# A change to a kernel

A Trainium2 kernel in raw Bass. Each change is traced through the code before it is run; then its result is given, and at the end why.

## The inputs

From the reference program:

~~~python
kernel_name = 'mk_early_fusion_d1_tok_img512_r4_da2f59'
~~~

The reference program's inputs, by name, type and shape:

~~~text
x: float32 [128, 3, 196, 196]
txt: float32 [128, 128, 128]
L0_tok_W: float32 [128, 588]
L0_tok_b: float32 [128]
L0_tok_token: float32 [1, 128]
L0_tok_pos: float32 [197, 128]
L0_attn_Wk: float32 [128, 32]
L0_attn_bk: float32 [32]
L0_attn_Wq: float32 [128, 32]
L0_attn_bq: float32 [32]
L0_attn_Wv: float32 [128, 128]
L0_attn_bv: float32 [128]
L0_attn_set_weights: float32 [4]
L0_attn_pos_freqs: float32 [8]
L0_attn_Wg: float32 [128, 128]
L0_attn_bg: float32 [128]
L0_attn_pos_weight: float32 [1]
L0_attn_Wo: float32 [128, 128]
L0_attn_bo: float32 [128]
L0_ffn_gate_w: float32 [64, 128]
L0_ffn_w1: float32 [64, 128, 64]
L0_ffn_w3: float32 [64, 128, 64]
L0_ffn_w2: float32 [64, 64, 128]
L0_ffn_sw1: float32 [128, 128]
L0_ffn_sw3: float32 [128, 128]
L0_ffn_sw2: float32 [128, 128]
~~~

## The kernel

This version passes the check below. Parts that the changes do not touch are left out, as marked.

~~~python
from contextlib import ExitStack
import numpy as np
import concourse.bass as bass
from concourse import mybir
F32 = mybir.dt.float32
BF16 = mybir.dt.bfloat16
I32 = mybir.dt.int32
U32 = mybir.dt.uint32
ALU = mybir.AluOpType
ACT = mybir.ActivationFunctionType
AX = mybir.AxisListType
B, C, H, G = 128, 3, 196, 14
P = H // G
D = 128
NIMG = G * G + 1
NTXT = 128
L = NIMG + NTXT
# ... lines 18 to 20 left out
PAIRS = B // 2
TILE = 128
TILES = [(0, TILE), (TILE, NIMG - TILE), (NIMG, NTXT)]
NT = len(TILES)
T1 = TILES[1][1]
BELOW = [L - i * TILE for i in range(NT)]
BEGIN = [sum(BELOW[0:i]) for i in range(NT + 1)]
CP = C * P
XW = G * H
PATCHES = G * G
CHUNKS = [(0, 5), (5, 5), (10, 4)]
COPIES = 3
SHIFT = 5
KROWS = COPIES * CP
# ... lines 35 to 38 left out
SPARE = 4 * TILE
# ... lines 40 to 51 left out
for _n, _w in (("ident", 128), ("pos", L), ("tok", 2 * NT), ("sel", SETS), ("query", 1), ("key", 1), ("delta", 2), ("dpos", 1),
# ... lines 53 to 57 left out
def constants():
# ... lines 59 to 63 left out
    put("ident", np.eye(128))
# ... lines 65 to 68 left out
    q1 = np.arange(TILE, L)[None, :]
    m1 = p + TILE <= q1
    q2 = np.arange(2 * TILE, L)[None, :]
    m2 = (p + NIMG <= q2) & (p + NIMG >= 2 * TILE)
    mask = np.concatenate([m0, m1, m2], 1).astype(np.float32)
    n = np.concatenate([invn[:, i * TILE:L] for i in range(NT)], 1)
# ... lines 75 to 80 left out
    put("delta", np.concatenate([-0.5 * query, -0.5 * ~query], 1))
    put("dpos", np.pi / 2 * (p < PLANES))
    put("absent", np.concatenate([2.0 * E * (p >= nt) for _ in range(2) for _, nt in TILES], 1))
    put("dump", TOKENS + p + TILE * np.arange(4)[None, :])
    put("empty", TOKENS + (8 * p + np.arange(8)[None, :]) % SPARE)
    return t
BEHIND = 2
class Pair:
    def __init__(self, c):
        self.c = c
    def back(self, n):
        return Pair(self.c - n)
    @property
    def u(self):
        return self.c % 2
    @property
    def x(self):
        return self.c % 4
    def runs(self, more=0):
        return 0 <= self.c < PAIRS + more
    def count(self):
        return self.c + 1
    def uses(self, of):
        return self.c // of + 1
LATER = tuple(range(8, PAIRS, 11))[0:5]
def later(pair):
# ... lines 107 to 112 stand in the diff
def wait(eng, sem, pair, back):
    q = pair.back(back)
    if q.runs():
        eng.wait_ge(sem, q.count())
def wait_dma(eng, sems, pair, each, back=0):
    q = pair.back(back)
    if q.runs():
        n = len(sems)
        eng.wait_ge(sems[q.c % n], q.uses(n) * (16 * each))
class Experts:
    def __init__(self, j, m):
        self.j, self.m = j, m
    def number(self):
        return self.j * 4 + self.m
    def next(self):
        return Experts(self.j, self.m + 1)
    @property
    def u(self):
        return self.m % 2
    @property
    def load(self):
        return self.m % 4
    def fixed(self):
        return isinstance(self.j, int)
def expert_pairs(eng, body):
    for n in range(E // 2):
        body(Experts(n // 4, n % 4))
def wait_expert(eng, sem, pair, back=0, each=1):
    n = pair.number() + (1 - back)
    if not pair.fixed() or n > 0:
        eng.wait_ge(sem, n * each)
def is_first(pair):
    return pair.fixed() and pair.number() == 0
def is_last(pair):
    return pair.fixed() and pair.number() == E // 2 - 1
def program(nc, t, out, slots_d):
    ctx = ExitStack()
    with ctx:
# ... lines 151 to 160 left out
        ident = cst("ident")
        w_tok = sb("w_tok", [KROWS, SHIFT, D])
# ... lines 163 to 165 left out
        pos_t = sb("pos_t", [D, NIMG])
# ... lines 167 to 177 left out
        sw1 = sb("sw1", [D, D])
        sw3 = sb("sw3", [D, D])
# ... lines 180 to 192 left out
        img = sb("img", [128, 2 * XW + XW + 2 * 2 * SHIFT * PATCHES])
        raw = img[0:2 * CP, 0:2 * XW].rearrange("p (u w) -> p u w", u=2)
        cols = img[0:2 * CP, 2 * XW:3 * XW].rearrange("p (b t) -> p b t", b=P)
        xk = img[0:KROWS, 3 * XW:].rearrange("p (u s m t) -> p u s m t", u=2, s=2, m=SHIFT)
        h_t = sb("h_t", [D, 2, 2 * TILE])
# ... lines 198 to 221 left out
        x2_t = sb("x2_t", [D, 2, L])
# ... lines 223 to 227 left out
        both = sb("both", [128, 2 * NT + 1, E], BF16)
# ... lines 229 to 244 left out
        sl = sb("sl", [D, 2, L])
        su = sb("su", [D, 2, L])
# ... lines 247 to 252 left out
        x2_l = sb("x2_l", [D, len(LATER), 2, L])
        rows_l = sb("rows_l", [128, len(LATER) - 1, 2 * NT, D])
        def rows_of(i):
            if i < len(LATER) - 1:
# ... lines 257 to 259 left out
        def columns_of(pair):
            return x2_l[:, LATER.index(pair.c)] if later(pair) else x2_t
# ... lines 262 to 273 left out
        xe_t = part(2, 4 * TILE)
# ... lines 275 to 281 left out
        epd = part(4)
        esum = part(4)
        edif = part(4)
        epm = part(4)
        esame = part(4)
        eplace = sb("eplace", [128, 4])
        emate = sb("emate", [128, 4])
        ekept = sb("ekept", [128, 4])
        edump = sb("edump", [128, 4])
        emove = sb("emove", [128, 4])
        etokf = sb("etokf", [128, 2, 4])
        etok = sb("etok", [128, 4, 4], I32)
        ye = part(4, 4, D)
        ysum = part(4, 4, D)
        mate = sb("mate", [128, 4, 4, CAP])
        bank = ctx.enter_context(nc.psum_tensor("bank", [128, 8, 512], F32))
        s_const, s_wload, s_init, s_small = sem("s_const"), sem("s_wload"), sem("s_init"), sem("s_small")
        s_zero = sem("s_zero")
        l_rows, l_f1, l_f3, l_sl = sem("l_rows"), sem("l_f1"), sem("l_f3"), sem("l_sl")
        l_su, l_o, l_fin, l_store = sem("l_su"), sem("l_o"), sem("l_fin"), sem("l_store")
        s_late, s_wtok = sem("s_late"), sem("s_wtok")
        s_pre_v, s_pre_a, s_pre_p, s_pre_pe = sem("s_pre_v"), sem("s_pre_a"), sem("s_pre_p"), sem("s_pre_pe")
        s_setup, s_mask, s_wraw = sem("s_setup"), sem("s_mask"), sem("s_wraw")
        s_xin, s_txt, s_store = sems("s_xin"), sems("s_txt"), sems("s_store")
        s_scat = [sem(f"s_scat{x}") for x in range(4)]
        s_spread = [sems(f"s_spread{n}") for n in range(COPIES)]
# ... lines 308 to 314 stand in the diff
        enames = """e_tr e_xt e_z e_silu e_g e_y0 e_sel e_wd e_wm e_w e_cur e_ya e_yb e_comb e_sum
            e_rows e_prep e_psum e_same e_pm e_place e_mate e_mt e_kept e_move e_tok""".split()
        X = {n: sem(n) for n in enames}
        e_load = [sem(f"e_load{i}") for i in range(4)]
        e_add = sems("e_add")
        block = ctx.enter_context(nc.Block())
        N_W = 5
        N_SMALL = 4
        N_LATE = 4 + 2 + 6 + 3
        def first_columns(eng, n):
            b0, count = CHUNKS[n]
            return eng.tensor_copy(cols[:, b0:b0 + count, :], raw[:, 0, :].rearrange("p (t b) -> p b t", b=P)[:, b0:b0 + count, :])
        colr = lambda n: t[n].rearrange("(h o) -> h o", o=1)
        row = lambda n, w: t[n].rearrange("(o h) -> o h", o=1).to_broadcast([128, w])
        @block.sync
        def _(sp):
            def empty_slots(n):
                pieces = SLOTS // 1024
                if n == 0:
                    sp.wait_ge(s_pre_p, 3)
                if 0 <= n < pieces:
                    sp.dma_start(slots_d.rearrange("(n p i) r -> n p i r", p=128, i=8)[n], init_rows[:, :, :]).then_inc(s_init, 16)
                if n == pieces:
                    sp.dma_start(out[TOKENS:TOKENS + SPARE, :].rearrange("(i p) d -> p i d", p=128), init_rows[:, 0:4, 0:D])\
                        .then_inc(s_init, 16)
            def load(q):
# ... lines 341 to 350 left out
            def text(q):
                wait(sp, S["v_hb"], q, 2)
                txt = t["txt"][2 * q.c:2 * q.c + 2]
                sp.dma_start(h[:, q.u, :, 2, :], txt.rearrange("s p d -> p s d")).then_inc(s_txt[q.u], 16)
            def spread(q, n):
                b0, nb = CHUNKS[n]
                for i in range(2):
                    sp.dma_start(xk[n * CP:(n + 1) * CP, q.u, i, 0:nb, :], cols[i * CP:(i + 1) * CP, b0:b0 + nb, :])\
# ... lines 359 to 368 left out
            def store(q):
                sp.wait_ge(S["v_fin"], q.count())
# ... lines 371 to 374 left out
            def load_later():
                sp.wait_ge(s_init, 16 * (SLOTS // 1024 + 1))
                for i, c in enumerate(LATER):
# ... lines 378 to 380 left out
                    for x, (t0, _) in enumerate(TILES):
                        sp.dma_start(f[:, x], o[t0:t0 + TILE]).then_inc(l_rows, 16)
            def body(k):
                n3 = k.back(-3)
                n2 = k.back(-2)
                n1 = k.back(-1)
                p3 = k.back(3)
                if n1.runs():
                    if not first(n1):
# ... lines 390 to 398 left out
                if n2.runs():
                    if not first(n2):
                        spread_2(n2)
                    if not first(n2):
                        spread_1(n2)
                    if not first(n2):
# ... lines 405 to 411 left out
            sp.dma_start(pos_raw[:, 0, :], t["L0_tok_pos"][0:TILE, :]).then_inc(s_wload, 16)
            sp.dma_start(pos_raw[0:T1, 1, :], t["L0_tok_pos"][TILE:NIMG, :]).then_inc(s_wload, 16)
# ... lines 414 to 453 left out
        def _(pool):
# ... lines 455 to 469 left out
            def ready(q):
                if first(q):
# ... lines 472 to 482 left out
            def body(k):
                p4 = k.back(4)
                p8 = k.back(8)
# ... lines 486 to 499 left out
            pool.wait_ge(l_store, 16 * NT * len(LATER))
# ... lines 501 to 514 left out
        def _(act):
# ... lines 516 to 537 left out
            def late_loads():
# ... lines 539 to 543 left out
                for name, dst in (("L0_attn_Wv", wv), ("L0_attn_Wg", wg), ("L0_attn_Wo", wo), ("L0_ffn_sw1", sw1),
                                  ("L0_ffn_sw3", sw3), ("L0_ffn_sw2", sw2)):
# ... lines 546 to 554 left out
            for i in range(2):
                act.dma_start(xk[CP:2 * CP, 0, i, 0:count, :], cols[i * CP:(i + 1) * CP, b0:b0 + count, :]).then_inc(s_spread[1][0], 16)
# ... lines 557 to 567 left out
            def normal_2(z):
                act.wait_ge(S["v_nb"], z.back(-BEHIND).count())
                wait_dma(act, s_scat, z, 4 * NT, 4)
                m = z.back(-BEHIND)
# ... lines 572 to 587 left out
            def shared_silu(z):
                act.wait_ge(S["pe_f1a"], z.count())
                if later(z):
                    a.activation(sl[:, 0, 0:TILE], bank[:, 0, 0:TILE], ACT.Silu).then_inc(S["a_sl"], 1)
                else:
                    a.activation(sl[:, :, :], bank[:, 0:2, 0:L], ACT.Silu).then_inc(S["a_sl"], 1)
            def columns_1(k):
                act.wait_ge(S["pe_tx"], k.count())
                if first(k):
# ... lines 597 to 602 left out
            def angles(k):
                act.wait_ge(S["pe_k"], k.count())
                a.activation(ph_t[:, :], bank[:, 3, 0:L], ACT.Tanh, bias=bkq[:, :]).then_inc(S["a_th"], 1)
            def distance(k):
                act.wait_ge(S["a_th"], k.count())
# ... lines 608 to 621 left out
            def gate(k):
                act.wait_ge(S["pe_g"], k.count())
                wait(act, S["v_u"], k, 1)
                a.activation(gt[:, :, :], bank[:, 4:6, 0:L], ACT.Tanh, bias=bg_half[:, :], scale=0.5)\
                    .then_inc(S["a_g"], 1)
# ... lines 627 to 630 left out
            def body(k):
                n1 = k.back(-1)
                p1 = k.back(1)
                p2 = k.back(2)
                p3 = k.back(3)
                p4 = k.back(4)
# ... lines 637 to 641 left out
                if p2.runs():
                    weighted_halves(p2)
# ... lines 644 to 673 left out
            def store_later(i):
                act.wait_ge(l_fin, i + 1)
                c = LATER[i]
# ... lines 677 to 680 left out
            for i in range(len(LATER)):
                act.wait_ge(l_f1, i + 1)
                if i == 0:
                    act.wait_ge(S["v_fin"], PAIRS)
                else:
                    act.wait_ge(l_su, i)
                a.activation(sl[:, :, :], bank[:, 1:3, 0:L], ACT.Silu).then_inc(l_sl, 1)
                if i > 1:
                    store_later(i - 2)
            for i in range(len(LATER) - 2, len(LATER)):
# ... lines 691 to 694 left out
                a.activation(xe_t[:, q.u, :], bank[:, q.u, :], ACT.Copy).then_inc(X["e_xt"], 1)
                wait_expert(act, X["e_z"], q)
                wait_expert(act, X["e_g"], q, 2)
                a.activation(ae[:, q.u, :], bank[:, 2 + q.u, 0:CAP], ACT.Silu).then_inc(X["e_silu"], 1)
            expert_pairs(act, expert)
        @block.tensor
        def _(pe):
            mm = nc.tensor.matmul
            tr = nc.tensor.transpose
            pe.wait_ge(s_const, 16)
            pe.wait_ge(s_pre_v, 1)
            for m in range(SHIFT):
                ins = tr(bank[0:KROWS, (4, 6)[m // 4], (m % 4) * D:(m % 4 + 1) * D], w_pad[:, m, :], ident)
            ins.then_inc(s_pre_pe, 1)
            pe.wait_ge(s_wload, 16 * N_W)
            tr(bank[:, 0, 0:TILE], pos_raw[:, 0, :], ident)
            tr(bank[:, 0, TILE:NIMG], pos_raw[0:T1, 1, :], ident[0:T1, 0:T1])
            tr(bank[:, 1, 0:E], gate_raw[:, :], ident[0:E, 0:E]).then_inc(s_pre_pe, 1)
            def position_products():
                pe.wait_ge(s_pre_a, 3)
                mm(bank[:, 2, 0:L], feat[:, 0:TILE], feat[:, :], start=True, stop=True)
                mm(bank[:, 7, 0:L - TILE], feat[:, TILE:2 * TILE], feat[:, TILE:L], start=True, stop=False,
                   skip_group_check=True)
                mm(bank[:, 7, BELOW[1]:BELOW[1] + BELOW[2]], feat[:, NIMG:L], feat[:, 2 * TILE:L], start=False, stop=True,
                   skip_group_check=True).then_inc(s_pre_pe, 1)
            def token(k):
# ... lines 721 to 732 stand in the diff
                pe.wait_ge(S["v_v"], y.count())
                for s in range(2):
                    ins = mm(bank[:, 4 + s, 0:L], wg[:, :], x_t[:, s, :], start=True, stop=True)
                ins.then_inc(S["pe_g"], 1)
            def token_rows(k):
                pe.wait_ge(S["v_ht"], k.count())
                for s in range(2):
                    for i in range(2):
# ... lines 741 to 750 stand in the diff
                ins.then_inc(S["pe_o"], 1)
            def scores(y):
                pe.wait_ge(S["a_qs"], y.count())
                pe.wait_ge(S["v_w"], y.count())
                wait(pe, S["a_sl"], y, 2)
                for i, (t0, _) in enumerate(TILES):
                    for s in range(2):
                        r = slice(64 * s, 64 * s + 64)
                        b = (6, 1)[s]
                        at = 0 if i < 2 else BELOW[1]
                        dst = bank[:, b + (i > 0), at:at + BELOW[i]]
                        ins = mm(dst, kq[r, y.u, 0, t0:t0 + TILE], kq[r, y.u, 1, i * TILE:L], start=(i < 2), stop=(i != 1),
                                 skip_group_check=True)
                ins.then_inc(S["pe_sc"], 1)
            def counts(w):
                pe.wait_ge(S["v_bp"], w.count())
                flat = both[:, :, :].rearrange("p t e -> p (t e)")
                n = 2 * NT + 1
                mm(bank[:, 0, 0:n * E], below[:, :], flat, start=True, stop=False)
                halves = bank[:, 0, 0:2 * NT * E].rearrange("p (j i e) -> p j i e", i=2, e=E)
                mm(halves[:, :, 1, :], ones[:, :], both[:, 0:2 * NT, :].rearrange("p (j i) e -> p j i e", i=2)[:, :, 0, :],
                   start=False, stop=False)
                for j in range(NT):
                    c = 2 * j + 2
                    ins = mm(bank[:, 0, c * E:n * E], ones[:, :], two[:, j:j + 1, :].to_broadcast([128, n - c, E]),
                             start=False, stop=(j == NT - 1))
                ins.then_inc(S["pe_pf"], 1)
            def position_out(y, s):
                for i in range(NT):
                    ins = mm(bank[:, 6 + s, i * TILE:L], v[:, y.u, s, i, :], pos_a[:, BEGIN[i]:BEGIN[i + 1]],
                             start=(i == 0), stop=(i == NT - 1))
                ins.then_inc(S[f"pe_pa{s}"], 1)
            def position_out_0(y):
                wait(pe, S["a_lg"], y, 2)
                position_out(y, 0)
            def position_out_1(y):
                position_out(y, 1)
            def phase_out(y, s):
                flat = a_t[:, s].rearrange("p a l -> p (a l)")
                for i in range(NT):
                    ins = mm(bank[:, 6 + s, i * TILE:L], v[:, y.u, s, i, :], flat[:, BEGIN[i]:BEGIN[i + 1]],
                             start=(i == 0), stop=(i == NT - 1))
                ins.then_inc(S[f"pe_ta{s}"], 1)
            def phase_out_0(y):
                pe.wait_ge(S["v_ma"], y.count())
                phase_out(y, 0)
            def phase_out_1(y):
                phase_out(y, 1)
            def transpose_2(z):
                pe.wait_ge(S["a_x2"], z.count())
                wait(pe, S["a_xt"], z, -2)
                for s in range(2):
                    for i, (t0, nt) in enumerate(TILES):
# ... lines 804 to 832 stand in the diff
                if first(k):
                    pe.wait_ge(s_setup, 1)
                for s in range(2):
                    for i, (t0, nt) in enumerate(TILES):
                        ins = tr(bank[:, 1 + s, t0:t0 + nt], xh[0:nt, s * NT + i, :], ident[0:nt, 0:nt])
                ins.then_inc(S["pe_tx"], 1)
            def logit_rows(z):
                pe.wait_ge(S["a_lgt"], z.count())
                for i, (t0, _) in enumerate(TILES):
                    ins = tr(bank[:, 6, i * TILE:(i + 1) * TILE], lg_t[:, t0:t0 + TILE], ident)
                ins.then_inc(S["pe_lg"], 1)
            def project(y):
                pe.wait_ge(S["v_tot"], y.count())
                for s in range(2):
                    for i, (t0, _) in enumerate(TILES):
                        ins = mm(bank[:, s, i * D:(i + 1) * D], tot[:, s, t0:t0 + TILE], wo[:, :], start=True, stop=True)
                ins.then_inc(S["pe_wo"], 1)
            def values(k):
                pe.wait_ge(S["a_xt"], k.count())
                wait(pe, S["v_fin"], k, 3)
                for s in range(2):
                    for i, (t0, _) in enumerate(TILES):
                        ins = mm(bank[:, 4 + s, i * D:(i + 1) * D], x_t[:, s, t0:t0 + TILE], wv[:, :], start=True, stop=True)
                ins.then_inc(S["pe_v"], 1)
            def angles(k):
                wait(pe, S["a_h"], k, -1)
                for s in range(2):
                    ins = mm(bank[64 * s:64 * s + 64, 3, 0:L], wkq[:, :], x_t[:, s, :], start=True, stop=True)
                ins.then_inc(S["pe_k"], 1)
            def body(k):
                p1 = k.back(1)
                p2 = k.back(2)
                p3 = k.back(3)
                p4 = k.back(4)
                if p3.runs():
                    project(p3)
                if p4.runs():
                    logit_rows(p4)
# ... lines 871 to 888 stand in the diff
                    counts(p4)
                    shared_out(p4)
                if k.runs():
                    token_rows(k)
                if p1.runs():
                    transpose_1(p1)
                if p2.runs():
                    phase_out_0(p2)
                    phase_out_1(p2)
                if p3.runs():
                    transpose_2(p3)
                if p1.runs():
                    values(p1)
                    angles(p1)
                if p3.runs():
                    logits(p3)
            steps(body, 0, 4)
            def later_hidden(i):
                if i == 0:
                    pe.wait_ge(S["a_lgt"], PAIRS)
                    pe.wait_ge(S["v_fin"], PAIRS)
                else:
                    pe.wait_ge(l_sl, i)
                for s in range(2):
                    ins = mm(bank[:, 1 + s, 0:L], sw1[:, :], x2_l[:, i, s, :], start=True, stop=True)
                ins.then_inc(l_f1, 1)
                if i:
                    pe.wait_ge(l_su, i)
                for s in range(2):
                    ins = mm(bank[:, 3 + s, 0:L], sw3[:, :], x2_l[:, i, s, :], start=True, stop=True)
                ins.then_inc(l_f3, 1)
            def later_out(i):
# ... lines 921 to 925 left out
                for s in range(2):
                    for x, (t0, _) in enumerate(TILES):
                        ins = mm(bank[:, 6 + s, x * D:(x + 1) * D], su[:, s, t0:t0 + TILE], sw2[:, :], start=True, stop=True)
                ins.then_inc(l_o, 1)
            later_hidden(0)
            for i in range(1, len(LATER)):
                later_hidden(i)
                later_out(i - 1)
            later_out(len(LATER) - 1)
            pe.wait_ge(l_fin, len(LATER))
            def turn(q):
                pe.wait_ge(e_load[q.load], (q.j + (q.m // 4 + 1)) * 64)
                wait_expert(pe, X["e_xt"], q, 2)
                for i in range(4):
                    ins = tr(bank[:, q.u, i * TILE:(i + 1) * TILE], rows[:, q.load, i, 0:D], ident)
                ins.then_inc(X["e_tr"], 1)
            def hidden(q):
                wait_expert(pe, X["e_xt"], q)
                wait_expert(pe, X["e_g"], q, 2)
                for i in range(2):
                    for e in range(2):
                        ins = mm(bank[64 * e:64 * e + 64, 2 + q.u, i * CAP:(i + 1) * CAP],
# ... lines 948 to 950 left out
            def result(q):
# ... lines 952 to 955 left out
                for i in range(2):
                    for e in range(2):
                        r = slice(64 * e, 64 * e + 64)
                        ins = mm(bank[:, 4 + 2 * e + q.u, i * D:(i + 1) * D], ge[r, q.u, i * TILE:(i + 1) * TILE],
                                 w2[r, q.load, :], start=True, stop=True)
                ins.then_inc(X["e_y0"], 1)
            def combine(q, back):
                u, b = (q.m - back) % 2, (q.m - back) % 4
                wait_expert(pe, X["e_mt"], q, back)
                wait_expert(pe, X["e_tok"], q, back)
                wait_expert(pe, X["e_yb"], q, back + 2)
                wait_expert(pe, X["e_ya"], q, back + 1)
                last = is_last(q) and back == 0
                for e, to in ((0, 6 + u), (1, 4 + (1 - u)))[0:1 if last else 2]:
                    for i in range(2):
                        for m in (2 * e, 2 * e + 1):
                            ins = mm(bank[:, to, CAP + i * D:CAP + (i + 1) * D], mate[:, b, m, i * TILE:(i + 1) * TILE],
# ... lines 973 to 989 left out
        def _(dve):
            vv = nc.vector
            TS, TT, STT = vv.tensor_scalar, vv.tensor_tensor, vv.scalar_tensor_tensor
# ... lines 993 to 998 left out
            vv.memset(h_t[:, :, NIMG:2 * TILE], 0.0)
# ... lines 1000 to 1020 left out
            for m in range(SHIFT):
                ins = vv.tensor_copy(w_tok[:, m, :], bank[0:KROWS, (4, 6)[m // 4], (m % 4) * D:(m % 4 + 1) * D])
            ins.then_inc(s_wtok, 1)
            dve.wait_ge(s_pre_pe, 2)
            TS(pos_t[:, 1:NIMG], bank[:, 0, 1:NIMG], b_col[:, :], None, ALU.add)
            for s in range(2):
                TS(h_t[:, s, 0:1], bank[:, 0, 0:1], tok_col[:, :], None, ALU.add)
# ... lines 1028 to 1032 left out
            link(TS(ph[:, 0, :], l_row, freq[:, :], TWO_PI, ALU.mult, ALU.mult))
            link(TS(ph[:, 1, :], ph[:, 0, :], float(1 / (2 * np.pi)), None, ALU.mult))
            link(TS(ph[:, 2, :], ph[:, 1, :], ROUND, None, ALU.add))
            link(TS(ph[:, 1, :], ph[:, 2, :], -ROUND, None, ALU.add))
            link(STT(ph[:, 2, :], ph[:, 1, :], -TP1, ph[:, 0, :], ALU.mult, ALU.add))
            link(STT(ph[:, 3, :], ph[:, 1, :], -TP2, ph[:, 2, :], ALU.mult, ALU.add))
            link(STT(ph[:, 2, :], ph[:, 1, :], -TP3, ph[:, 3, :], ALU.mult, ALU.add))
            link(TS(ph[:, 0, :], ph[:, 2, :], cst("dpos", 40), None, ALU.subtract))
            link(STT(ph[:, 3, :], ph[:, 0, :], -1.0, ph[:, 0, :], ALU.mult, ALU.max))
            link(TS(ph[:, 2, :], ph[:, 3, :], -1.0, float(np.pi / 2), ALU.mult, ALU.add))
# ... lines 1043 to 1045 left out
            link(TS(setx[:, 2 * SETS:3 * SETS], setx[:, SETS:2 * SETS], wcol[:, 3:4], None, ALU.mult))
            link(TT(setx[:, 3 * SETS:4 * SETS], setx[:, 2 * SETS:3 * SETS], cst("sel"), ALU.mult))
# ... lines 1048 to 1050 left out
            def finish_setup():
                dve.wait_ge(s_mask, 16)
                vv.tensor_copy(below[:, :], cst("below"))
                dve.wait_ge(s_late, 16 * N_LATE)
                TS(bg_half[:, :], bg_col[:, :], 0.5, None, ALU.mult)
                dve.wait_ge(s_pre_pe, 3)
                link(STT(pos_a[:, 0:L], bank[:, 2, 0:L], wcol[:, 6:7], cst("maskn")[:, 0:L], ALU.mult, ALU.mult))
                link(STT(pos_a[:, L:], bank[:, 7, 0:BELOW[1] + BELOW[2]], wcol[:, 6:7], cst("maskn")[:, L:], ALU.mult, ALU.mult))
                vv.memset(wcol[:, 7:8], 0.0).then_inc(s_setup, 1)
            def moments(q):
                wait(dve, S["v_st1"], q, 0)
                wait(dve, S["v_st2"], q, 2)
                TT(ms[:, q.u], st[:, q.u, :, 1], st[:, q.u, :, 4], ALU.add)
                TT(dm[:, :], st[:, q.u, :, 1], st[:, q.u, :, 4], ALU.subtract)
                TT(m2[:, :], st[:, q.u, :, 2], st[:, q.u, :, 5], ALU.add).then_inc(S["v_mm"], 1)
            def square(q):
                dve.wait_ge(S["v_mm"], q.count())
                TT(dd[:, :], dm[:, :], dm[:, :], ALU.mult).then_inc(S["v_dd"], 1)
            def total(q):
                dve.wait_ge(S["v_dd"], q.count())
                STT(vs[:, :], dd[:, :], D / 4.0, m2[:, :], ALU.mult, ALU.add).then_inc(S["v_vs"], 1)
            def scaled(q):
                dve.wait_ge(S["v_vs"], q.count())
                TS(ve[:, q.u], vs[:, :], 1.0 / D, LN_EPS, ALU.mult, ALU.add).then_inc(S["v_ve"], 1)
            def bias_scale(q):
                dve.wait_ge(S["p_rs"], q.count())
                half = 0 if q.runs() else 2 * NT
# ... lines 1078 to 1084 stand in the diff
                    finish_setup()
            def indices(w):
                dve.wait_ge(S["v_imax"], w.count())
                TT(xs[:, w.x, :, E_COL:E_COL + 2], topi[:, :, 0:2],
                   cst("absent").rearrange("p (t o) -> p t o", o=1).to_broadcast([128, 2 * NT, 2]), ALU.add).then_inc(S["v_idx"], 1)
            def one_hot(w):
                dve.wait_ge(S["v_idx"], w.count())
                for r in range(2):
                    ins = TT(hot[:, r, :, :], cst("iota")[:, 0:E].rearrange("p (o e) -> p o e", o=1).to_broadcast([128, 2 * NT, E]),
                             xs[:, w.x, :, E_COL + r:E_COL + r + 1].to_broadcast([128, 2 * NT, E]), ALU.is_equal)
                ins.then_inc(S["v_hot"], 1)
            def either(w):
                dve.wait_ge(S["v_hot"], w.count())
                TT(both[:, 0:2 * NT, :], hot[:, 0, :, :], hot[:, 1, :, :], ALU.add).then_inc(S["v_both"], 1)
            def block_pairs(w):
                dve.wait_ge(S["v_both"], w.count())
                pairs = both[:, 0:2 * NT, :].rearrange("p (j i) e -> p j i e", i=2)
                TT(two[:, :, :], pairs[:, :, 0, :], pairs[:, :, 1, :], ALU.add).then_inc(S["v_bp"], 1)
            def image_stats(k):
                dve.wait_ge(S["a_h"], k.count())
                for i in (0, 1, NT, NT + 1):
                    ins = vv.bn_stats(st[:, k.u, i, :], h[:, k.u, i // NT, i % NT, :])
                ins.then_inc(S["v_st1"], 1)
            def add_shared(w):
                dve.wait_ge(S["pe_o"], w.count())
                wait_dma(dve, s_store, w, NT, 2)
                if later(w):
                    vv.tensor_copy(fin[:, w.u], h2[:, w.u]).then_inc(S["v_fin"], 1)
                    return
                TT(fin[:, w.u].rearrange("p (s t) d -> p s (t d)", s=2), bank[:, 4:6, 0:NT * D],
                   h2[:, w.u].rearrange("p (s t) d -> p s (t d)", s=2), ALU.add).then_inc(S["v_fin"], 1)
            def mask(y, s, done, b):
                TT(a_t[:, s, 0, :], bank[:, b, 0:L], cst("maskn")[:, 0:L], ALU.mult)
                n = BELOW[1] + BELOW[2]
                TT(a_t[:, s, 1, 0:n], bank[:, b + 1, 0:n], cst("maskn")[:, L:], ALU.mult).then_inc(S[done], 1)
# ... lines 1120 to 1124 left out
            def running(w):
                dve.wait_ge(S["pe_pf"], w.count())
                prev, now = carry[:, 1 - w.u, :], carry[:, w.u, :]
                TT(cnt[:, :, :], bank[:, 0, 0:2 * NT * E].rearrange("p (t e) -> p t e", e=E),
                   prev.rearrange("p (o e) -> p o e", o=1).to_broadcast([128, 2 * NT, E]), ALU.add)
                TT(now, bank[:, 0, 2 * NT * E:(2 * NT + 1) * E], prev, ALU.add).then_inc(S["v_cnt"], 1)
            def pick(w):
                dve.wait_ge(S["v_cnt"], w.count())
                for r in range(2):
                    ins = TT(picked[:, r, :, :], hot[:, r, :, :], cnt[:, :, :], ALU.mult)
# ... lines 1135 to 1139 left out
            def over_full(w):
                dve.wait_ge(S["v_place"], w.count())
                place = xs[:, w.x, :, P_COL:P_COL + 2].rearrange("p t r -> p r t")
                expert = xs[:, w.x, :, E_COL:E_COL + 2].rearrange("p t r -> p r t")
                TS(over[:, :, :], place, CAP - 0.5, FAR, ALU.is_gt, ALU.mult)
                STT(slotf[:, :, :], expert, float(CAP), place, ALU.mult, ALU.add).then_inc(S["v_over"], 1)
            def slots(w):
                dve.wait_ge(S["v_over"], w.count())
                TT(slot[:, w.x, :, :], slotf[:, :, :], over[:, :, :], ALU.add).then_inc(S["v_slot"], 1)
            def text_stats(q):
                wait_dma(dve, s_txt, q, 1)
                for i in (2, NT + 2):
                    ins = vv.bn_stats(st[:, q.u, i, :], h[:, q.u, i // NT, i % NT, :])
            def weigh_position(y):
                dve.wait_ge(S["a_g"], y.count())
                dve.wait_ge(S["pe_pa0"], y.count())
                STT(gpos[:, :, :], gt[:, :, :], -1.0, bank[:, 6:8, 0:L], ALU.add, ALU.mult).then_inc(S["v_w"], 1)
            def weigh_sets(y):
                dve.wait_ge(S["pe_ta1"], y.count())
                STT(gsets[:, :, :], gt[:, :, :], 1.0, bank[:, 6:8, 0:L], ALU.add, ALU.mult).then_inc(S["v_u"], 1)
            def mix(y):
                dve.wait_ge(S["v_u"], y.count())
                TT(tot[:, :, :], gsets[:, :, :], gpos[:, :, :], ALU.subtract).then_inc(S["v_tot"], 1)
            def residual(k):
                TT(hbo[:, k.u], h[:, k.u].rearrange("p s t d -> p (s t) d"), xh[:, :, :], ALU.add).then_inc(S["v_hb"], 1)
            def residual_bias(k):
                TT(hbo[:, k.u], hbo[:, k.u], bo_row[:, :].rearrange("p (o d) -> p o d", o=1).to_broadcast([128, 2 * NT, D]),
                   ALU.add)
            def shared_product(z):
# ... lines 1169 to 1175 stand in the diff
                for i in range(2 * NT):
                    ins = vv.max(top[:, i, :], lg[:, i, :])
                ins.then_inc(S["v_max"], 1)
            def second_rows(y):
                dve.wait_ge(S["pe_wo"], y.count())
                TT(h2[:, y.u].rearrange("p (s t) d -> p s (t d)", s=2), bank[:, 0:2, 0:NT * D],
                   hbo[:, y.u].rearrange("p (s t) d -> p s (t d)", s=2), ALU.add).then_inc(S["v_h2"], 1)
            def low_high(z):
                dve.wait_ge(S["v_max"], z.count())
                TS(lo[:, :, :], top[:, :, 0:2], -1.0, None, ALU.min)
                TS(hi[:, :, :], top[:, :, 0:2], -1.0, None, ALU.max).then_inc(S["v_lohi"], 1)
            def second_stats(y):
                dve.wait_ge(S["v_h2"], y.count())
                for i in range(2 * NT):
                    ins = vv.bn_stats(st[:, y.back(-BEHIND).u, 2 * NT + i, :], h2[:, y.u, i, :])
                ins.then_inc(S["v_st2"], 1)
            def top_indices(z):
                for i in range(2 * NT):
                    ins = vv.max_index(topi[:, i, :], top[:, i, :], lg[:, i, :])
                ins.then_inc(S["v_imax"], 1)
            def score_reciprocal(z):
                dve.wait_ge(S["v_lohi"], z.count())
                vv.reciprocal(rlo[:, :, :], lo[:, :, :])
            def score_low(z):
                dve.wait_ge(S["a_small"], z.count())
                STT(sgl[:, :, :], rlo[:, :, :], 0.5 / SIG_M1, slo[:, :, :], ALU.mult, ALU.mult)
            def score(z):
                STT(sg[:, :, :], thi[:, :, :], 1.0, sgl[:, :, :], ALU.add, ALU.mult).then_inc(S["v_sg"], 1)
            def score_sum(z):
                dve.wait_ge(S["v_sg"], z.count())
                STT(ssum[:, :], sg[:, :, 0], 1e-20, sg[:, :, 1], ALU.add, ALU.add)
            def score_inverse(z):
                vv.reciprocal(sinv[:, :], ssum[:, :]).then_inc(S["v_sinv"], 1)
            def gate_weights(z):
                dve.wait_ge(S["v_sinv"], z.count())
                for r in range(2):
                    ins = STT(xs[:, z.x, :, W_COL + r], sg[:, :, r], ROUTE, sinv[:, :], ALU.mult, ALU.mult)
            def value_rows(k):
                dve.wait_ge(S["pe_v"], k.count())
                TT(v[:, k.u], bank[:, 4:6, 0:NT * D].rearrange("p s (t d) -> p s t d", d=D),
                   bv_row[:, :].rearrange("p (a b d) -> p a b d", a=1, b=1).to_broadcast([128, 2, NT, D]), ALU.add)\
                    .then_inc(S["v_v"], 1)
            def body(k):
                p1 = k.back(1)
                p2 = k.back(2)
                p3 = k.back(3)
                p4 = k.back(4)
                if p2.runs():
                    value_rows(p2)
                    residual(p2)
                if p1.runs():
                    image_stats(p1)
                if p3.runs():
                    second_rows(p3)
                if p4.runs():
                    top_values(p4)
                if p3.runs():
                    second_stats(p3)
                if p1.runs(BEHIND):
                    moments(p1)
                if p4.runs():
                    low_high(p4)
                if p1.runs(BEHIND):
                    square(p1)
                    total(p1)
                    scaled(p1)
                if p4.runs():
# ... lines 1243 to 1250 stand in the diff
                if p1.runs(BEHIND):
                    bias_scale(p1)
                if k.runs():
# ... lines 1254 to 1264 stand in the diff
                    mask_0(p2)
                if p4.runs():
                    running(p4)
                    score_sum(p4)
                    pick(p4)
                    add_shared(p4)
                    places(p4)
                    score_inverse(p4)
                    over_full(p4)
                    gate_weights(p4)
                    slots(p4)
                if p2.runs():
                    weigh_sets(p2)
                    mix(p2)
            steps(body, 0, 4)
            def later_product(i):
                dve.wait_ge(l_f3, i + 1)
                dve.wait_ge(l_sl, i + 1)
                if i == 0:
                    dve.wait_ge(S["pe_o"], PAIRS)
                else:
                    dve.wait_ge(l_o, i)
                TT(su[:, :, :], sl[:, :, :], bank[:, 3:5, 0:L], ALU.mult).then_inc(l_su, 1)
            def later_sum(i):
                dve.wait_ge(l_o, i + 1)
                r = rows_of(i).rearrange("p (s t) d -> p s (t d)", s=2)
                TT(r, bank[:, 6:8, 0:NT * D], r, ALU.add).then_inc(l_fin, 1)
            later_product(0)
            dve.wait_ge(l_rows, 16 * NT * len(LATER))
            for i in range(1, len(LATER)):
                later_product(i)
                later_sum(i - 1)
            later_sum(len(LATER) - 1)
            def prepare(q):
# ... lines 1299 to 1303 left out
                TT(esum[:, :], col(E_COL), col(E_COL + 1), ALU.add).then_inc(X["e_sum"], 1)
                TT(ewd[:, :], col(W_COL), col(W_COL + 1), ALU.subtract).then_inc(X["e_wd"], 1)
                TT(epd[:, :], col(P_COL + 1), col(P_COL), ALU.subtract)
                wait_expert(dve, X["e_cur"], q)
                TT(esel[:, :], col(E_COL), ecur[:, u, :], ALU.is_equal).then_inc(X["e_sel"], 1)
                wait_expert(dve, X["e_sum"], q)
                STT(edif[:, :], ecur[:, u, :], -2.0, esum[:, :], ALU.mult, ALU.add).then_inc(X["e_psum"], 1)
                wait_expert(dve, X["e_wd"], q)
                wait_expert(dve, X["e_sel"], q)
                TT(epm[:, :], esel[:, :], epd[:, :], ALU.mult).then_inc(X["e_pm"], 1)
                TT(ewm[:, :], esel[:, :], ewd[:, :], ALU.mult).then_inc(X["e_wm"], 1)
                wait_expert(dve, X["e_psum"], q)
                TS(esame[:, :], edif[:, :], 1.0, -1000.0, ALU.is_equal, ALU.mult).then_inc(X["e_same"], 1)
                wait_expert(dve, X["e_pm"], q)
                TT(eplace[:, :], epm[:, :], col(P_COL), ALU.add).then_inc(X["e_place"], 1)
                wait_expert(dve, X["e_wm"], q)
                TT(ew[:, u, :], ewm[:, :], col(W_COL + 1), ALU.add).then_inc(X["e_w"], 1)
                TT(edump[:, :], cst("dump")[:, 0:4], col(T_COL), ALU.subtract)
# ... lines 1322 to 1331 left out
                TT(emove[:, :], ekept[:, :], edump[:, :], ALU.mult).then_inc(X["e_move"], 1)
                wait_expert(dve, X["e_move"], q)
                TT(etokf[:, u, :], emove[:, :], col(T_COL), ALU.add).then_inc(X["e_prep"], 1)
            def gated(q):
                wait_expert(dve, X["e_silu"], q)
                wait_expert(dve, X["e_y0"], q, 2)
                TT(ge[:, q.u, :], ae[:, q.u, :], bank[:, 2 + q.u, CAP:2 * CAP], ALU.mult).then_inc(X["e_g"], 1)
            def weighted(q):
# ... lines 1340 to 1343 left out
                for i in range(4):
                    TS(ye[:, q.load, i, :], bank[:, 4 + 2 * (i // 2) + q.u, (i % 2) * D:(i % 2 + 1) * D],
                       ew[:, q.u, i:i + 1], None, ALU.mult)
                wait_expert(dve, X["e_prep"], q)
                vv.tensor_copy(etok[:, q.load, :], etokf[:, q.u, :]).then_inc(X["e_tok"], 1)
            def finish_even(q):
# ... lines 1350 to 1354 left out
                TT(ysum[:, q.load, 0:2, :], bank[:, 4 + q.u, CAP:CAP + 2 * D].rearrange("p (i d) -> p i d", d=D),
                   ye[:, q.load, 0:2, :], ALU.add).then_inc(X["e_ya"], 1)
            def finish_odd(q, back):
                u, b = (q.m - back) % 2, (q.m - back) % 4
                wait_expert(dve, X["e_comb"], q, back)
                TT(ysum[:, b, 2:4, :], bank[:, 6 + u, CAP:CAP + 2 * D].rearrange("p (i d) -> p i d", d=D),
# ... lines 1361 to 1397 left out
~~~

## The check

Each version is built for the chip and then run in the instruction-level simulator with its race detector on. The run must end, and the outputs must be finite and agree with the reference within bounds. A version can fail by a data race, a semaphore race, a deadlock, NaN or inf, wrong values, a read of memory that it has not written, or a refusal by the build. The simulator fills memory that was never written with NaN and refuses most reads of bytes that still belong to an earlier tile.

## Change 1, to the kernel above

~~~diff
--- before.py
+++ after.py
@@ -107,6 +107,8 @@
     return pair.c in LATER
 def first(pair):
     return pair.c == 0
+def products(pair):
+    return pair.count() - sum(c <= pair.c for c in LATER)
 def steps(body, begin, end):
     for k in range(begin, PAIRS + end):
         body(Pair(k))
@@ -308,7 +310,7 @@
         names = """pe_tok pe_th pe_tx pe_k pe_v pe_g pe_sc pe_pf pe_pa0 pe_pa1 pe_ta0 pe_ta1 pe_tx2 pe_f1a  pe_lgt  pe_f3b pe_lg pe_wo pe_o
             v_ht  v_st1 v_mm v_dd v_vs v_ve v_nb v_v v_ma v_mb v_w v_u v_tot v_hb  v_h2 v_st2
              v_max v_lohi v_imax v_idx v_hot v_both v_bp v_cnt v_pick v_place v_over v_slot v_fin
-              v_sg  v_sinv
+              v_sg  v_sinv v_su
             a_d0 a_d1 a_d2 a_h a_xh a_xt a_th a_abs a_sin a_qs a_g a_x2 a_x2t a_lgt a_sl a_lg a_small
             p_rs""".split()
         S = {n: sem(n) for n in names}
@@ -721,12 +723,12 @@
                 wait_dma(pe, s_spread[0], k, 2)
                 wait_dma(pe, s_spread[1], k, 2)
                 wait_dma(pe, s_spread[2], k, 2)
-                wait(pe, S["a_g"], k, 2)
+                wait(pe, S["a_th"], k, 2)
                 if first(k):
                     pe.wait_ge(s_wtok, 1)
                 for m in range(SHIFT):
                     r = slice(0, KROWS if m + (COPIES - 1) * SHIFT < P else KROWS - CP)
-                    ins = mm(bank[:, 5, 0:2 * PATCHES], w_tok[r, m, :], xk[r, k.u, :, m, :],
+                    ins = mm(bank[:, 3, 0:2 * PATCHES], w_tok[r, m, :], xk[r, k.u, :, m, :],
                              start=(m == 0), stop=(m == SHIFT - 1))
                 ins.then_inc(S["pe_tok"], 1)
             def gates(y):
@@ -741,10 +743,10 @@
                         ins = tr(bank[:, 3, (2 * s + i) * D:(2 * s + i + 1) * D], h_t[:, s, i * TILE:(i + 1) * TILE], ident)
                 ins.then_inc(S["pe_th"], 1)
             def shared_out(w):
-                wait(pe, S["v_ht"], w, -4)
                 if later(w):
                     tr(bank[:, 4, 0:TILE], ident, ident).then_inc(S["pe_o"], 1)
                     return
+                pe.wait_ge(S["v_su"], products(w))
                 for s in range(2):
                     for i, (t0, _) in enumerate(TILES):
                         ins = mm(bank[:, 4 + s, i * D:(i + 1) * D], su[:, s, t0:t0 + TILE], sw2[:, :], start=True, stop=True)
@@ -804,29 +806,31 @@
                         ins = tr(bank[:, 1 + s, t0:t0 + nt], xs[0:nt, z.x, s * NT + i, 0:D], ident[0:nt, 0:nt])
                 ins.then_inc(S["pe_tx2"], 1)
             def shared_3b(z):
-                wait(pe, S["v_fin"], z, 1)
-                wait(pe, S["a_g"], z, -2)
                 if later(z):
-                    tr(bank[:, 4, 0:TILE], ident, ident).then_inc(S["pe_f3b"], 1)
+                    wait(pe, S["v_fin"], z, 1)
+                    wait(pe, S["a_g"], z, -2)
+                    tr(bank[:, 5, 0:TILE], ident, ident).then_inc(S["pe_f3b"], 1)
                 else:
-                    mm(bank[:, 4, 0:L], sw3[:, :], x2_t[:, 1, :], start=True, stop=True).then_inc(S["pe_f3b"], 1)
+                    mm(bank[:, 5, 0:L], sw3[:, :], x2_t[:, 1, :], start=True, stop=True).then_inc(S["pe_f3b"], 1)
             def shared_1a(z):
-                if later(z):
-                    tr(bank[:, 0, 0:TILE], ident, ident).then_inc(S["pe_f1a"], 1)
-                else:
-                    mm(bank[:, 0, 0:L], sw1[:, :], x2_t[:, 0, :], start=True, stop=True).then_inc(S["pe_f1a"], 1)
+                wait(pe, S["v_h2"], z, -1)
+                if not later(z):
+                    mm(bank[:, 0, 0:L], sw1[:, :], x2_t[:, 0, :], start=True, stop=True)
             def logits(z):
                 pe.wait_ge(S["a_x2t"], z.count())
                 for s in range(2):
                     ins = mm(bank[E * s:E * s + E, 2, 0:L], gate_t[:, :], columns_of(z)[:, s, :], start=True, stop=True)
                 ins.then_inc(S["pe_lgt"], 1)
             def shared_1b(z):
-                wait(pe, S["v_h2"], z, -1)
-                if not later(z):
-                    mm(bank[:, 1, 0:L], sw1[:, :], x2_t[:, 1, :], start=True, stop=True)
+                if later(z):
+                    tr(bank[:, 0, 0:TILE], ident, ident).then_inc(S["pe_f1a"], 1)
+                else:
+                    mm(bank[:, 1, 0:L], sw1[:, :], x2_t[:, 1, :], start=True, stop=True).then_inc(S["pe_f1a"], 1)
             def shared_3a(z):
                 if not later(z):
-                    mm(bank[:, 3, 0:L], sw3[:, :], x2_t[:, 0, :], start=True, stop=True)
+                    wait(pe, S["v_fin"], z, 1)
+                    wait(pe, S["a_g"], z, -2)
+                    mm(bank[:, 4, 0:L], sw3[:, :], x2_t[:, 0, :], start=True, stop=True)
             def transpose_1(k):
                 pe.wait_ge(S["a_xh"], k.count())
                 wait(pe, S["v_mb"], k, 1)
@@ -871,18 +875,18 @@
                 if p2.runs():
                     gates(p2)
                     position_out_1(p2)
+                if k.runs():
+                    token(k)
+                    if first(k):
+                        position_products()
                 if p4.runs():
+                    shared_1a(p4)
                     shared_1b(p4)
                 if p2.runs():
                     position_out_0(p2)
                 if p4.runs():
                     shared_3a(p4)
                     shared_3b(p4)
-                    shared_1a(p4)
-                if k.runs():
-                    token(k)
-                    if first(k):
-                        position_products()
                 if p2.runs():
                     scores(p2)
                 if p4.runs():
@@ -1078,7 +1082,7 @@
                 STT(nb[:, q.u, half:], ms[:, q.u, half:], -0.5, rs[:, q.u, half:], ALU.mult, ALU.mult).then_inc(S["v_nb"], 1)
             def token_sum(k):
                 dve.wait_ge(S["pe_tok"], k.count())
-                TT(h_t[:, :, 1:NIMG], bank[:, 5, 0:2 * PATCHES].rearrange("p (s t) -> p s t", s=2),
+                TT(h_t[:, :, 1:NIMG], bank[:, 3, 0:2 * PATCHES].rearrange("p (s t) -> p s t", s=2),
                    pos_t[:, 1:NIMG].rearrange("p (o t) -> p o t", o=1).to_broadcast([D, 2, PATCHES]), ALU.add)\
                     .then_inc(S["v_ht"], 1)
                 if first(k):
@@ -1169,7 +1173,7 @@
                 dve.wait_ge(S["pe_f3b"], z.count())
                 dve.wait_ge(S["a_sl"], z.count())
                 if not later(z):
-                    TT(su[:, :, :], sl[:, :, :], bank[:, 3:5, 0:L], ALU.mult)
+                    TT(su[:, :, :], sl[:, :, :], bank[:, 4:6, 0:L], ALU.mult).then_inc(S["v_su"], 1)
             def top_values(z):
                 dve.wait_ge(S["a_lg"], z.count())
                 TS(xs[:, z.x, :, T_COL], xs[:, z.x, :, T_COL], 8.0 * L, None, ALU.add)
@@ -1243,8 +1247,6 @@
                     top_indices(p4)
                     score_reciprocal(p4)
                     indices(p4)
-                if p2.runs():
-                    weigh_position(p2)
                 if p4.runs():
                     one_hot(p4)
                     score_low(p4)
@@ -1254,11 +1256,15 @@
                     text_stats(k)
                 if p4.runs():
                     either(p4)
-                    shared_product(p4)
+                if k.runs():
+                    token_sum(k)
+                if p4.runs():
                     block_pairs(p4)
                     score(p4)
-                if k.runs():
-                    token_sum(k)
+                if p2.runs():
+                    weigh_position(p2)
+                if p4.runs():
+                    shared_product(p4)
                 if p2.runs():
                     residual_bias(p2)
                     mask_1(p2)
~~~

### Trace

1. The hunks, in the diff's order.
- `products(pair)`: counts the pairs up to c that are not in `LATER`.
- New semaphore `v_su`.
- `token`: output moves from bank 5 to bank 3; its wait changes from `a_g` to `a_th`, both at back 2.
- `shared_out`: drops the `v_ht` wait and adds `v_su >= products(w)` for non-later pairs.
- `shared_3b`: bank 4 becomes 5. `shared_3a`: bank 3 becomes 4, with waits on `v_fin` and `a_g`. `shared_1a` takes the `v_h2` wait; `shared_1b` takes the `pe_f1a` increment.
- Tensor body: `token(k)` comes earlier; `shared_1a` goes before `shared_1b`.
- `token_sum` reads bank 3; `shared_product` reads banks 4:6 and increments `v_su`.
- Vector body: `token_sum` comes earlier; `weigh_position`, then `shared_product`, go after `score`.

2. `products`. `LATER` is 8, 19, 30, 41, 52. For c=0 the value is 1; for c=7, 8; for c=9, 10-1=9; for c=63, 64-5=59. `shared_product` increments only under `if not later(z)`, so pair 9 makes the ninth increment. One engine increments and the value only rises. The counts agree.

3. Banks 4 and 5 in a middle trip, k=20. `values(18)` wrote them in body 19 and `value_rows(18)` reads them. `gates(18)` waits for `v_v`, writes them, and the Scalar gate reads them. `shared_3a(16)` waits `v_fin` for 15 and `wait(pe, S["a_g"], z, -2)`, which is pair 18, before bank 4; `shared_3b` follows on the same queue into bank 5. The product reads 4:6 and raises `v_su`; `shared_out(16)` waits for it before overwriting. `values(19)` waits `v_fin` for 16. Each reader finishes before the next writer.

4. Later pair, k=12, p4=8. `shared_3a` does nothing; `shared_3b` performs both waits and transposes into bank 5. `shared_out` transposes into bank 4 without `v_su`. Is there an unordered reader of bank 4? The Scalar gate for pair 10 is covered by `a_g` in `shared_3b`. The later `add_shared` reads `h2`, not PSUM. This closes.

5. `su` and `sl`. `su` is rewritten by product z; `add_shared(z-1)` has already waited for `pe_o(z-1)` on Vector, so the readers are done. `sl` is rewritten by silu z after `pe_f1a(z)`, which follows `shared_out(z-1)` and its `v_su` wait on the tensor queue. For a later z-1 nothing reads `sl`, and z-2 was waited for earlier.

6. Bank 3 in a middle trip. `angles(18)` in body 19 waits `a_h` for pair 19, writes bank 3, and its reader raises `a_th`. `token(20)` waits `a_th` for 18. `token_sum(20)` reads 392 fp32, inside one bank of 512, and raises `v_ht`; `token_rows(20)` waits for that before writing bank 3. `angles(19)` then waits `a_h(20)`. The rotation is ordered.

7. First trips. k=0: the setup products shown use banks 0, 1, 2, 4, 6 and 7, so bank 3 is free. k=1: `a_th` at back 2 names pair -1, so there is no wait. `token_rows(0)` left transposes in bank 3, and their reader raises `a_h(0)`. Is that reader finished before `token(1)` writes? `angles` did not run in body 0, so no tensor wait on `a_h` has happened. The only other gate is `s_spread` for pair 1. Those DMAs follow column copies for pair 1; the semaphore names `a_d0`, `a_d1`, `a_d2` and `n1` in the Scalar body suggest that Scalar makes them in body 0. If one comes after the `a_h(0)` copy, Scalar's strict FIFO, as the Trainium skill's PSUM page gives it, carries the order. The deciding lines are left out.

8. Banks 0 and 1. `shared_1a(z)` now waits `v_h2(z+1)`, so `second_rows` has finished with `project`'s output, and `shared_1b` follows in queue order. `pe_f1a` is raised after both writes. MATMULs complete in program order, as the Trainium skill states on its tensor engine page, so silu sees both. `scores` waits `a_sl(y-2)` before bank 1, and `counts` comes after `scores`.

9. Tail, k=66 and 67. `scores` does not run, so its `a_sl` wait is absent. `counts(62)` writes bank 0 after only `v_bp(62)`. Formerly `shared_product`, with its `a_sl` wait, stood before `block_pairs`; now it stands after. Is silu's read of bank 0 still ordered? `score_low(62)` precedes `block_pairs` on Vector and waits `a_small(62)`. If Scalar issues silu before the `a_small` operation, the chain closes. `a_small` needs `v_lohi`, which comes after `top_values` and `low_high`, while silu needs only `pe_f1a`. Silu first is the natural order, but the printed Scalar body does not show it. This stays the second exposed place.

10. Deadlock. Tensor order: gates, token(k), 1a, 1b, position_out_0, 3a, 3b, scores, counts, shared_out, token_rows. Vector order: token_sum(k), block_pairs, weigh_position(p2), shared_product. `token_sum` needs `pe_tok`, issued early. `weigh_position` needs `a_g` and `pe_pa0`, both before `scores`, which waits `v_w`. `counts` needs `v_bp`, before `weigh_position`. `shared_out` needs `v_su`, whose inputs `pe_f3b` and `a_sl` come from earlier tensor work. Scalar order is unaltered: `scores` already demanded `a_sl` before `token_rows`, so the new `v_su` wait adds no cycle through `a_h`.

11. Other reuse. `h_t` is rewritten by `token_sum(k)` after `pe_tok(k)`, which follows `token_rows(k-1)` on the tensor queue. `x2_t` is read by the shared products before `transpose_2(p3)` raises `pe_tx2`, so its next writer is later. `bank[:, 4:6, 0:L]` is a legal operand in place of 3:5, with `sl` as the SBUF input. Banks 6:8 stay held until `v_w`.

12. Forecast. No printed line yields wrong values or a cycle. The riskiest accesses are `token(1)` on bank 3 and `counts(62)` on bank 0. The first is held by `wait_dma(pe, s_spread[2], k, 2)` and its siblings through the Scalar copies, the second by `dve.wait_ge(S["a_small"], z.count())`. Both depend on a plausible Scalar order. A pass is somewhat likelier; the alternative is a race at one of these two.

Verdict before the run: it passes the check (chance of passing: 57 in 100).

### Result

The version failed with a data race.

~~~text
PsumBankConflict: PSUM bank conflict (core 0): PE WRITE(bank) and the earlier Activation READ(bank) both use PSUM bank 0, partitions 0-31, and nothing orders them: the earlier instruction is Activation instruction #2124 and engine PE is only synchronized with Activation instructions through #2123.
Prior Instruction I-7794 : ACT Activation wait:S[pe_f1a]>=63 out=[dt.float32@sl_set:[[650, 128], [1, 650]]] in=[dt.float32@bank_set:[[4096, 128], [512, 2], [1, 325]], 0, 1, 0] func=ActivationFunctionType.Silu  update:S[a_sl]++1
Current Instruction I-14419 :  PE Matmult wait:S[v_bp]>=63 out=[dt.float32@bank_set:[[4096, 128], [1, 448]]] in=[dt.bfloat16@both_set:[[448, 128], [1, 448]], dt.bfloat16@below_set:[[128, 128], [1, 128]]] start_tensor_calc=True stop_tensor_calc=False tile_size=(128, 128) tile_position=(0, 0) 
~~~

## Trying a fix

Step 9 names this: Activation instruction #2124, silu 62, reads bank 0; `counts(62)` waits only for `v_bp` 63, reaching #2123. `counts` must wait for `a_sl`. Moving `shared_1a` before the `v_fin` wait likewise exposes `running(62)` to `shared_1a(63)`; waiting for `v_cnt` orders that.

~~~diff
--- before.py
+++ after.py
@@ -767,4 +767,5 @@
             def counts(w):
                 pe.wait_ge(S["v_bp"], w.count())
+                pe.wait_ge(S["a_sl"], w.count())
                 flat = both[:, :, :].rearrange("p t e -> p (t e)")
                 n = 2 * NT + 1
@@ -815,4 +816,5 @@
             def shared_1a(z):
                 wait(pe, S["v_h2"], z, -1)
+                wait(pe, S["v_cnt"], z, 1)
                 if not later(z):
                     mm(bank[:, 0, 0:L], sw1[:, :], x2_t[:, 0, :], start=True, stop=True)
~~~

The `a_sl` wait orders silu before `counts`, also when `scores` no longer runs. Silu needs `pe_f1a`, issued earlier, so no cycle is expected. The `v_cnt` wait names `running(z-1)` of the previous trip and orders its bank 0 reads before `shared_1a(z)`. Both semaphores rise again only after later tensor work. The left-out Scalar lines could still hide another tail dependency, but the printed orders favour a pass. Chance of passing: 87 in 100.

The patched version passed the check.

The run confirms that the version with both waits passes the check; it was not run on a chip. The `a_sl` wait cures the reported race. In middle trips `scores` and `v_h2` already carry both orders, so no printed overlap or part of the change is given up. The `v_cnt` hunk was not tested alone. The try states that exposure as fact, though it rests on left-out Scalar lines and is only likely.

## Why change 1 failed

The rule, from the Trainium skill's PSUM page: two engines on one bank and quadrant need an ordering. Before the change Vector ran `shared_product`, with its own `a_sl` wait, ahead of `block_pairs`, so `v_bp` carried that order into the tail. On a chip an overlap raises a collision and the reader mostly gets wrong data, by that page; whether the timings overlap was not run.

The trace in hindsight. Step 9 reached the right place and left it exposed, but leaned on "Silu first is the natural order". That order was assumed, and step 12 still counted `a_small` as protection. The message refutes it: the `a_small` wait of `score_low(62)` stands before `block_pairs(62)`, yet the order reached only #2123, so silu 62 comes after the `a_small` instruction on Scalar. The printed code showed that `block_pairs` no longer followed an `a_sl` wait for its own pair.

Step 8 is also false in the last trip. "`shared_1a(z)` now waits `v_h2(z+1)`" fails for z=63, since `wait` skips pair 64. Formerly `shared_3b`'s `v_fin` wait stood before `shared_1a`, and `add_shared(62)` follows `running(62)` on Vector. A second race there is likely but was never reported by a run; the patched version closes it by waiting for `v_cnt` directly.

Step 7's doubt about `token(1)` needed no mending: the patched version passed without a wait added there. The counts in step 2 hold.

To carry over. When a change moves an instruction that waits on a semaphore, check which later increments used to carry that wait and what replaces it, in the middle trips and separately in the first and last ones, because helpers such as `wait` skip pairs outside the range and guarded calls such as `scores` vanish. A chain that rests on an assumed order on another engine is still open.
